# A change to a kernel

A Trainium2 kernel in Tile. Each change is traced through the code before it is run; then its result is given, and at the end why.

## The inputs

From the reference program:

~~~python
kernel_name = 'mk_perceiver_d1_seqx_r2_a373e8'
~~~

The reference program's inputs, by name, type and shape:

~~~text
x: float32 [8, 64, 512]
ctx_1024: float32 [8, 1601, 512]
mask_BxS2_if0: int32 [8, 1601]
L0_xattn_Wk: float32 [512, 512]
L0_xattn_bk: float32 [512]
L0_xattn_Wv: float32 [512, 512]
L0_xattn_bv: float32 [512]
L0_xattn_Wq: float32 [512, 512]
L0_xattn_bq: float32 [512]
L0_xattn_Woff: float32 [80, 512]
L0_xattn_boff: float32 [80]
L0_xattn_Wo: float32 [512, 512]
L0_xattn_bo: float32 [512]
L0_attn_log_A: float32 [512]
L0_attn_W_B: float32 [512, 512]
L0_attn_b_B: float32 [512]
L0_attn_W_C: float32 [512, 512]
L0_attn_b_C: float32 [512]
L0_attn_W_D: float32 [512, 512]
L0_attn_b_D: float32 [512]
L0_attn_log_dt: float32 [1]
L0_ffn_router_weight: float32 [16, 512]
L0_ffn_router_bias: float32 [16]
L0_ffn_w_gate: float32 [16, 256, 512]
L0_ffn_w_up: float32 [16, 256, 512]
L0_ffn_w_down: float32 [16, 512, 256]
~~~

## The kernel

This version passes the check below. Parts that the changes do not touch are left out, as marked.

~~~python
import math
from contextlib import ExitStack, contextmanager
import ml_dtypes
import numpy as np
import concourse.bass as bass
import concourse.bacc as bacc
import concourse.tile as tile
from concourse import mybir
from concourse.bass_utils import run_bass_kernel_spmd
from concourse.masks import make_identity
from concourse._compat import with_exitstack
F32 = mybir.dt.float32
F32R = mybir.dt.float32r
BF16 = mybir.dt.bfloat16
F16 = mybir.dt.float16
I32 = mybir.dt.int32
U32 = mybir.dt.uint32
AF = mybir.ActivationFunctionType
ALU = mybir.AluOpType
AX = mybir.AxisListType
PSUM = bass.MemoryType.PSUM
P = 128
B, Q, D = 8, 64, 512
T = B * Q
H, HD, NK = 16, 32, 5
S = 1601
NC = D // P
NT = T // P
HT = T // 2
E, I = 16, 256
LO_POS, HI_POS = 96, 1569
NQ = NK * Q
BLOCKS = [3, 3, 3, 2, 2, 2] + [1] * 4 + [0] * 6
ORDER = [0, 6, 1, 7, 2, 8, 3, 9, 4, 5]
UNITS = [r for r in ORDER for _ in range(BLOCKS[r])]
NU = len(UNITS)
FEW = [10, 11, 12, 13]
CAP = 32
VP = 5
WAT = 7
ROWS = "AAPAPAPA", "APAPADDA"
KVAT = [0, 1, 2, 3, 5, 7]
PS = 3, 2
FEWAT = [3, 6, 10, 13]
NM = NU + len(FEW)
NOVER = 15
MAGIC = 12582912.0
NBLK = 13
class Work:
    def __init__(self, nc):
        self.nc = nc
    def split(self, hi, lo, src, lo_eng=None, hi_eng=None):
        nc = self.nc
        if hi_eng is None:
            self.hi = nc.scalar.copy(hi, src)
        else:
            self.hi = hi_eng.tensor_copy(hi, src)
        return (lo_eng or nc.vector).tensor_tensor(lo, src, hi, ALU.subtract)
    def mm3(self, out, lh, rh, steps, more_follow=False):
        n = len(steps)
        for i, k in enumerate(steps):
            lhi, llo = lh(k)
            rhi, rlo = rh(k)
            last = i == n - 1 and not more_follow
            self.nc.tensor.matmul(out, lhi, rlo, start=(i == 0), stop=False)
            self.nc.tensor.matmul(out, lhi, rhi, start=False, stop=False)
            mm = self.nc.tensor.matmul(out, llo, rhi, start=False, stop=last)
        return mm
def layernorms(nc, pool, xs, outs, tag, centred=None):
    V = nc.vector
    n = len(xs)
    mv = pool.tile([P, n, 2], F32, name=f"bmv{tag}", tag=f"bmv{n}")
    for i, x in enumerate(xs):
        st = pool.tile([P, 6], F32, name=f"bst{tag}{i}", tag="bst")
        V.bn_stats(st, x)
        V.bn_aggr(mv[:, i], st)
    if centred:
        for i, x in enumerate(xs):
            V.tensor_scalar(outs[i], x, mv[:, i, 0:1], None, ALU.subtract)
            centred(i, outs[i])
    ve = pool.tile([P, n], F32, name=f"ve{tag}", tag=f"ve{n}")
    V.tensor_scalar(ve, mv[:, :, 1], 1e-5, None, ALU.add)
    xh = pool.tile([P, n], F32, name=f"xh{tag}", tag=f"xh{n}")
    V.tensor_scalar(xh, ve, -0.5, None, ALU.mult)
    sh = pool.tile([P, n], I32, name=f"sh{tag}", tag=f"sh{n}")
    V.tensor_scalar(sh, ve.bitcast(I32), 1, None, ALU.arith_shift_right)
    y = pool.tile([P, n], F32, name=f"y{tag}", tag=f"y{n}")
    V.tensor_scalar(y.bitcast(I32), sh, -1.0, 1597463007.0, ALU.mult, ALU.add)
    t = pool.tile([P, n], F32, name=f"t{tag}", tag=f"t{n}")
    for _ in range(3):
        if n == 1:
            V.scalar_tensor_tensor(t, y, y, xh, ALU.mult, ALU.mult)
        else:
            V.tensor_tensor(t, y, y, ALU.mult)
            V.tensor_tensor(t, t, xh, ALU.mult)
        V.scalar_tensor_tensor(y, t, 1.5, y, ALU.add, ALU.mult)
    if not centred:
        for i, x in enumerate(xs):
            last = V.tensor_scalar(outs[i], x, mv[:, i, 0:1], y[:, i:i + 1], ALU.subtract, ALU.mult)
        return last
    return y
@with_exitstack
def tile_perceiver(ctx: ExitStack, tc: tile.TileContext, a, out, dbg=None):
    nc = tc.nc
    wk = Work(nc)
    dbg = dbg or {}
    V = nc.vector
    const = ctx.enter_context(tc.tile_pool(name="const", bufs=1))
    ident = const.tile([P, P], F32, name="ident")
    make_identity(nc, ident)
    xv = a["x"].rearrange("(t p) d -> p t d", p=P)
    cones = const.tile([P, 120], F32, name="cones")
    V.memset(cones, 1.0)
    farflag = const.tile([1, 1], I32, name="farflag")
    small = ctx.enter_context(tc.tile_pool(name="small", bufs=4))
    dram = ctx.enter_context(tc.tile_pool(name="dram", bufs=1, space=bass.MemoryType.DRAM))
    xn2d = dram.tile([T, D], F32, name="xn2d")
    ixd = dram.tile([NT, 2, 80, Q], F32, name="ixd")
    pools = {}
    def psum(stack, w, n):
        if w:
            pools["w"] = stack.enter_context(tc.tile_pool(name="psW", bufs=w, space=PSUM))
        pools["n"] = stack.enter_context(tc.tile_pool(name="psN", bufs=n, space=PSUM))
    def wide(nm):
        return pools["w"].tile([P, 1024], F32, name=nm, tag="w")
    def narrow(nm):
        return pools["n"].tile([P, 512], F32, name=nm, tag="n")
    def after(first, second):
        tc.add_manual_dep(second.ins, first.ins.name, mybir.DependencyInfo(
            mybir.DependencyClass.NoSync, mybir.DependencyReason.DATA), reason="order")
    @contextmanager
    def in_order(*engines):
        bb = nc.cur_bb.bb
        n = len(bb.instructions)
        yield
        prev = {}
        for i in bb.instructions[n:]:
            if i.engine in engines:
                if i.engine in prev:
                    tc.add_manual_dep(i, prev[i.engine], mybir.DependencyInfo(
                        mybir.DependencyClass.NoSync, mybir.DependencyReason.DATA), reason="order")
                prev[i.engine] = i.name
    def transposed(xn, hi, lo, tt, nm):
        ps = narrow(f"tr{nm}")
        for c in range(NC):
            nc.tensor.transpose(ps[:, c * P:(c + 1) * P], xn[:, c * P:(c + 1) * P], ident)
        v = ps.rearrange("p (c t) -> p c t", c=NC)
        return wk.split(hi[:, :, tt * P:(tt + 1) * P], lo[:, :, tt * P:(tt + 1) * P], v)
    def route_constants():
        c = {}
        for nm, sh, dtp in (("rbR", [P, E], F32), ("c_iota", [P, P], F32), ("c_tri", [P, 2, P], BF16),
                            ("c_jlt", [P, 4, 4], F32), ("c_ntok", [P, NT], F32), ("c_tok", [P, NT], F32),
                            ("c_idx", [P, P], F16), ("c_shift", [CAP, 4, P], BF16), ("c_few", [E, P], BF16),
                            ("c_rev", [1, E], BF16), ("c_c16", [P, P], BF16), ("c_rk", [E, 2, P], BF16),
                            ("c_ecol", [E, 1], BF16)):
            c[nm] = rt.tile(sh, dtp, name=nm)
            nc.sync.dma_start(c[nm], a[nm])
        return c
    rt = ctx.enter_context(tc.tile_pool(name="rt", bufs=1))
    pools["r"] = rt
    lg = rt.tile([P, NT, E], F32, name="lg")
    NK4 = NT * 4
    def r_(shape, nm, dtp=F32):
        return pools["r"].tile([P] + shape, dtp, name=nm, tag=nm)
    def route_half(h, rs, before=None):
        if h == 0:
            rs.update(rows=[], sc=r_([NT, E], "scs"), ch=r_([NT, 4, 4], "ch"), oh=r_([NT, 4, E], "oh", BF16),
                      msk=r_([NT, E], "msk", BF16), jblk=r_([NT, E], "jblk"), rank=r_([NT, E], "rank", BF16),
                      posk=r_([NT, 4], "posk"), R=r_([NK4, P], "R", F16))
        sc, ch, oh, msk, jblk, rank, posk = (rs[k] for k in ("sc", "ch", "oh", "msk", "jblk", "rank", "posk"))
        iot, tri = rs["c_iota"], rs["c_tri"]
        n2 = slice(2 * h, 2 * h + 2)
        def f_(shape, nm, dtp=F32):
            return rt.tile([P] + shape, dtp, name=f"{nm}{h}", tag=f"{nm}{h}")
        nc.scalar.activation(sc[:, n2], lg[:, n2], AF.Sigmoid)
        V.tensor_tensor(ch[:, n2].rearrange("p t g i -> p t (g i)"), sc[:, n2],
                        rs["rbR"][:, None, :].to_broadcast([P, 2, E]), ALU.add)
        chg = ch[:, n2].rearrange("p t g i -> p (t g) i")
        mx2 = f_([8, 2], "mx2")
        s3 = f_([8, 3], "s3")
        V.tensor_tensor(mx2, chg[:, :, 0:4:2], chg[:, :, 1:4:2], ALU.max)
        V.tensor_tensor(s3[:, :, 0:2], chg[:, :, 0:4:2], chg[:, :, 1:4:2], ALU.add)
        V.tensor_tensor(s3[:, :, 2:3], mx2[:, :, 0:1], mx2[:, :, 1:2], ALU.add)
        gs = f_([2, 4], "gs")
        V.tensor_reduce(gs.rearrange("p t g -> p (t g)"), s3, axis=AX.X, op=ALU.max)
        sh = [P, 2, 4, 4]
        gi = gs[:, :, :, None].to_broadcast(sh)
        gj = gs[:, :, None, :].to_broadcast(sh)
        c1 = f_([2, 4, 4], "c1")
        c2 = f_([2, 4, 4], "c2")
        V.tensor_tensor(c2, gj, gi, ALU.is_equal)
        V.tensor_tensor(c1, gj, gi, ALU.is_gt)
        V.tensor_tensor(c2, c2, rs["c_jlt"][:, None].to_broadcast(sh), ALU.mult)
        V.tensor_tensor(c1, c1, c2, ALU.add)
        rk = f_([8], "rk")
        V.tensor_reduce(rk, c1.rearrange("p t i j -> p (t i) j"), axis=AX.X, op=ALU.add)
        V.tensor_scalar(rk, rk, 2.0, -1.0e9, ALU.is_ge, ALU.mult)
        V.tensor_tensor(chg, chg, rk[:, :, None].to_broadcast([P, 8, 4]), ALU.add)
        m8 = f_([2, 8], "m8")
        i8 = f_([2, 8], "i8", U32)
        for t in range(2):
            V.max_with_indices(m8[:, t], i8[:, t], ch[:, 2 * h + t].rearrange("p g i -> p (g i)"))
        idf = f_([2, 4], "idf")
        V.tensor_copy(idf, i8[:, :, 0:4])
        sh = [P, 8, E]
        V.tensor_tensor(oh[:, n2].rearrange("p t k e -> p (t k) e"), iot[:, None, 0:E].to_broadcast(sh),
                        idf.rearrange("p t k -> p (t k)")[:, :, None].to_broadcast(sh), ALU.is_equal)
        with nc.allow_low_precision(reason="sums of four numbers 0 or 1 with at most one 1"):
            V.tensor_reduce(msk[:, n2], oh[:, n2].rearrange("p t k e -> p t e k"), axis=AX.X, op=ALU.add)
        pr = narrow(f"rank{h}")
        for t in range(2 * h, 2 * h + 2):
            o_ = pr[:, (t % 2) * E:(t % 2 + 1) * E]
            mm = nc.tensor.matmul(o_, tri[:, 0], msk[:, t], start=True, stop=(t == 0))
            if before:
                after(before, mm)
            for s_ in range(t):
                nc.tensor.matmul(o_, tri[:, 1], msk[:, s_], start=False, stop=(s_ == t - 1))
        rs[f"pr{h}"] = pr
    def route_places(h, rs):
        oh, jblk, rank, posk, R = (rs[k] for k in ("oh", "jblk", "rank", "posk", "R"))
        n2 = slice(2 * h, 2 * h + 2)
        prv = rs[f"pr{h}"][:, :2 * E].rearrange("p (t e) -> p t e", t=2)
        V.tensor_scalar(jblk[:, n2], prv, 1.0 / 128.0, -63.5 / 128.0, ALU.mult, ALU.add)
        V.tensor_scalar(jblk[:, n2], jblk[:, n2], MAGIC, -MAGIC, ALU.add, ALU.add)
        V.scalar_tensor_tensor(rank[:, n2], jblk[:, n2], -128.0, prv, ALU.mult, ALU.add)
        tmp = rt.tile([P, 2, 4, E], BF16, name=f"tmp{h}", tag=f"tmp{h}")
        V.tensor_tensor(tmp, oh[:, n2], rank[:, n2, None, :].to_broadcast([P, 2, 4, E]), ALU.mult)
        V.tensor_reduce(posk[:, n2], tmp, axis=AX.X, op=ALU.add)
        npk = rt.tile([P, 2, 4], F32, name=f"npk{h}", tag=f"npk{h}")
        V.tensor_scalar(npk, posk[:, n2], -1.0, None, ALU.mult)
        for i in range(8):
            t, k = 2 * h + i // 4, i % 4
            if ROWS[h][i] == "A":
                far = rt.tile([P, P], F16, name=f"far{h}{i}", tag=f"far{i % 2}")
                nc.scalar.activation(far, rs["c_idx"], AF.Abs, bias=npk[:, i // 4, k:k + 1])
                rs["act"] = nc.scalar.activation(R[:, 4 * t + k], far, AF.Relu, bias=rs["c_tok"][:, t:t + 1],
                                                 scale=rs["c_ntok"][:, t:t + 1])
            else:
                def row(eng, o, p_, t):
                    return eng.tensor_scalar(o, rs["c_idx"], p_, rs["c_tok"][:, t:t + 1], ALU.is_equal, ALU.mult)
                args = R[:, 4 * t + k], posk[:, t, k:k + 1], t
                if ROWS[h][i] == "D":
                    rs["rows"].append(lambda a=args: row(V, *a))
                else:
                    row(nc.gpsimd, *args)
    def route_order(rs):
        msk, iot, tri = (rs[k] for k in ("msk", "c_iota", "c_tri"))
        pk = wide("key")
        one = tri[0:1, 1]
        for t in range(NT):
            nc.tensor.matmul(pk[:, :E], rs["c_c16"], msk[:, t], start=(t == 0), stop=False)
        nc.tensor.matmul(pk[:, :E], one, rs["c_rev"], start=False, stop=True)
        for t in range(NT):
            nc.tensor.matmul(pk[:E, E:E + 1], msk[:, t], rs["c_c16"][:, 0:1], start=(t == 0), stop=False)
        nc.tensor.matmul(pk[:E, E:E + 1], rs["c_rev"], one[:, 0:1], start=False, stop=True)
        key = rt.tile([E, E + 1], F32, name="key", tag="key")
        V.tensor_copy(key, pk[:E, :E + 1])
        GT = rt.tile([E, E], BF16, name="GT", tag="GT")
        V.tensor_scalar(GT, key[:, :E], key[:, E:E + 1], None, ALU.is_lt)
        po = wide("order")
        nc.tensor.matmul(po[:E, :E], tri[:E, 1, :E], GT, start=True, stop=True)
        nc.tensor.matmul(po[:E, E:E + 1], GT, tri[:E, 1, 0:1], start=True, stop=True)
        OT = rt.tile([E, E], BF16, name="OT", tag="OT")
        V.tensor_scalar(OT, po[:E, :E], rs["c_tok"][:E, 0:1], -1.0, ALU.subtract, ALU.is_equal)
        OF = rt.tile([E, E], BF16, name="OF", tag="OF")
        V.scalar_tensor_tensor(OF, key[:, :E], 16.0 * (CAP + 1), OT, ALU.is_lt, ALU.mult)
        rc = rt.tile([E, 1], F32, name="rc", tag="rc")
        V.tensor_copy(rc, po[:E, E:E + 1])
        Oc = rt.tile([E, E], BF16, name="Oc", tag="Oc")
        V.tensor_scalar(Oc, iot[:E, :E], rc, None, ALU.is_equal)
        pb = narrow("tb")
        nc.tensor.matmul(pb[:, E:2 * E], rs["c_rk"][:, 1], OT, start=True, stop=True)
        nc.tensor.matmul(pb[:, :E], rs["c_rk"][:, 0], OT, start=True, stop=False)
        nc.tensor.matmul(pb[:, :E], rs["c_few"], OF, start=False, stop=True)
        nc.tensor.matmul(pb[0:1, 2 * E:3 * E], rs["c_ecol"], Oc, start=True, stop=True)
        eri = rt.tile([1, E], I32, name="eri", tag="eri")
        rs["copy"] = V.tensor_copy(eri, pb[0:1, 2 * E:3 * E])
        rs.update(pb=pb, eri=eri, pk=pk)
    def chosen(rs, un, n, nm):
        tmp = r_([NT, 4, E], "tmp", BF16)
        unk = r_([NK4], "unk")
        V.tensor_tensor(tmp, rs["oh"], un[:, :, None, :].to_broadcast([P, NT, 4, E]), ALU.mult)
        V.tensor_reduce(unk, tmp.rearrange("p t k e -> p (t k) e"), axis=AX.X, op=ALU.add)
        UO = r_([NK4, n], f"UO{nm}", F16)
        sh = [P, NK4, n]
        V.tensor_tensor(UO, rs["c_idx"][:, None, 1:n + 1].to_broadcast(sh), unk[:, :, None].to_broadcast(sh),
                        ALU.is_equal)
        return UO
    def slot_tokens(rs, UO, n):
        pt = narrow("slots")
        for i in range(NK4):
            nc.tensor.matmul(pt[:, :n], rs["R"][:, i], UO[:, i], start=(i == 0), stop=(i == NK4 - 1))
        return pt
    def slot_weights(rs, UO, n, nm, before=None, behind=None):
        sh = [P, NK4, n]
        VW = r_([NK4, 3, n], f"VW{nm}", BF16)
        for i in range(3):
            vw = V.tensor_tensor(VW[:, :, i], UO, rs["wp"][:, i, :, None].to_broadcast(sh), ALU.mult)
            if behind:
                after(behind, vw)
        pw = narrow(f"slotw{nm}")
        for i in range(NK4):
            mm = nc.tensor.matmul(pw[:, :3 * n], rs["R1"][:, i], VW[:, i].rearrange("p v u -> p (v u)"),
                                  start=(i == 0), stop=(i == NK4 - 1))
            if i == 0 and before:
                after(before, mm)
        s3 = r_([3, n], f"s3{nm}")
        V.tensor_copy(s3.rearrange("p v u -> p (v u)"), pw[:, :3 * n])
        return s3
    def summed(s3, sw):
        V.tensor_tensor(sw, s3[:, 0], s3[:, 1], ALU.add)
        V.tensor_tensor(sw, sw, s3[:, 2], ALU.add)
    def scatter_places(tok, sidx, emp):
        V.tensor_scalar(emp, tok, 0.5, 4096.0, ALU.is_lt, ALU.mult)
        return V.scalar_tensor_tensor(sidx, tok, -1.0, emp, ALU.add, ALU.add)
    def route_units(rs):
        pb, jblk = rs["pb"], rs["jblk"]
        tbp = pb[:, :2 * E].rearrange("p (i e) -> p i e", i=2)
        un, inm = r_([NT, E], "un", BF16), r_([NT, E], "inm", BF16)
        shE = [P, NT, E]
        first = [V.tensor_tensor(inm, jblk, tbp[:, 0, None, :].to_broadcast(shE), ALU.is_lt),
                 V.tensor_tensor(un, jblk, tbp[:, 1, None, :].to_broadcast(shE), ALU.add),
                 V.tensor_tensor(un, un, inm, ALU.mult)]
        for op, row in zip(first[1:], rs["rows"]):
            after(op, row())
        UO = chosen(rs, un, NM, "m")
        pt = slot_tokens(rs, UO, NM)
        gidx = r_([NU + 1], "gidx", I32)
        last = V.tensor_scalar(gidx[:, :NU], pt[:, :NU], -1.0, 0.0, ALU.add, ALU.max)
        tok = r_([NM], "tok")
        after(last, V.tensor_copy(tok, pt[:, :NM]))
        tb, cnt = r_([2, E], "tb"), r_([E], "cnt")
        after(last, V.tensor_copy(tb, tbp))
        after(last, V.tensor_copy(cnt, rs["pk"][:, :E]))
        rs.update(cnt=cnt, gidx=gidx, UO=UO, tok=tok, tb=tb, last=last)
    def route_weights(rs, early, behind, before):
        oh, sc, UO, R, tok = (rs[k] for k in ("oh", "sc", "UO", "R", "tok"))
        sidx, sw = rs["sidx"], rs["sw"]
        scatter_places(tok[:, :NU], sidx[:, :NU], r_([NU], "emp"))
        R1 = r_([NK4, P], "R1", BF16)
        after(early, V.tensor_scalar(R1, R, 1.0, None, ALU.min))
        tmp = r_([NT, 4, E], "tmpw")
        after(early, V.tensor_tensor(tmp, oh, sc[:, :, None, :].to_broadcast([P, NT, 4, E]), ALU.mult))
        wts = r_([NT, 4], "wts")
        wtf = wts.rearrange("p t k -> p (t k)")
        V.tensor_reduce(wtf, tmp.rearrange("p t k e -> p (t k) e"), axis=AX.X, op=ALU.add)
        wsum = r_([NT], "wsum")
        V.tensor_reduce(wsum, wts, axis=AX.X, op=ALU.add)
        V.tensor_scalar(wsum, wsum, 1e-20, None, ALU.add)
        V.reciprocal(wsum, wsum)
        V.tensor_tensor(wts, wts, wsum[:, :, None].to_broadcast([P, NT, 4]), ALU.mult)
        V.tensor_scalar(wts, wts, 2.5, None, ALU.mult)
        wp = r_([3, NK4], "wp", BF16)
        w1 = r_([NK4], "w1")
        V.tensor_copy(wp[:, 0], wtf)
        V.tensor_tensor(w1, wtf, wp[:, 0], ALU.subtract)
        V.tensor_copy(wp[:, 1], w1)
        V.tensor_tensor(wp[:, 2], w1, wp[:, 1], ALU.subtract)
        rs.update(wp=wp, R1=R1)
        s3 = slot_weights(rs, UO, NM, "m", before, behind)
        summed(s3[:, :, :NU], sw[:, :NU])
        rs["s3"] = s3
    def route_few(rs):
        tok, gidx, sidx, sw, s3 = (rs[k] for k in ("tok", "gidx", "sidx", "sw", "s3"))
        nf = len(FEW)
        few = rt.tile([CAP, 5, nf], BF16, name="few", tag="few")
        hund = rt.tile([CAP, nf], F32, name="hund", tag="hund")
        tf = tok[:CAP, NU:NM]
        V.tensor_scalar(hund, tf, 1.0 / 16.0, -0.46875, ALU.mult, ALU.add)
        V.tensor_scalar(hund, hund, MAGIC, -MAGIC, ALU.add, ALU.add)
        V.tensor_scalar(few[:, 0], hund, 16.0, None, ALU.mult)
        V.scalar_tensor_tensor(few[:, 1], hund, -16.0, tf, ALU.mult, ALU.add)
        V.tensor_copy(few[:, 2:], s3[:CAP, :, NU:NM])
        pf = narrow("few")
        for g in range(nf):
            nc.tensor.matmul(pf[:, :5], rs["c_shift"][:, g], few[:, :, g], start=(g == 0), stop=(g == nf - 1))
        f5 = r_([5], "f5")
        V.tensor_copy(f5, pf[:, :5])
        tfew = r_([1], "tfew")
        V.tensor_tensor(tfew, f5[:, 0:1], f5[:, 1:2], ALU.add)
        V.tensor_scalar(gidx[:, NU:], tfew, -1.0, 0.0, ALU.add, ALU.max)
        scatter_places(tfew, sidx[:, NU:], r_([1], "empf"))
        summed(f5[:, 2:, None], sw[:, NU:])
        blk = r_([E], "blk")
        V.tensor_scalar(blk, rs["cnt"], 1.0 / 2048.0, 0.49245, ALU.mult, ALU.add)
        V.tensor_scalar(blk, blk, MAGIC, -MAGIC, ALU.add, ALU.add)
        over = r_([E], "over")
        V.tensor_tensor(over, blk, rs["tb"][:, 0], ALU.subtract)
        V.tensor_scalar(over, over, 0.0, None, ALU.max)
        oend = r_([E], "oend")
        V.tensor_tensor_scan(oend, rs["c_tri"][:, 1, :E], over, 0.0, ALU.mult, ALU.add)
        nov = rt.tile([1, 1], I32, name="nov", tag="nov")
        V.tensor_copy(nov, oend[0:1, E - 1:E])
        rs.update(over=over, oend=oend, nov=nov)
    def route_beyond(rs):
        jblk, tb, over, oend, iot = (rs[k] for k in ("jblk", "tb", "over", "oend", "c_iota"))
        ob = r_([E], "ob")
        V.tensor_tensor(ob, oend, over, ALU.subtract)
        V.scalar_tensor_tensor(ob, ob, 1.0, tb[:, 0], ALU.add, ALU.subtract)
        un, inm = r_([NT, E], "un", BF16), r_([NT, E], "inm", BF16)
        shE = [P, NT, E]
        V.tensor_tensor(inm, jblk, tb[:, 0, None, :].to_broadcast(shE), ALU.is_ge)
        V.tensor_tensor(un, jblk, ob[:, None, :].to_broadcast(shE), ALU.add)
        V.tensor_tensor(un, un, inm, ALU.mult)
        UO = chosen(rs, un, NOVER, "o")
        tok = r_([NOVER], "toko")
        V.tensor_copy(tok, slot_tokens(rs, UO, NOVER)[:, :NOVER])
        gidx, sidx, emp, sw = (r_([NOVER], f"{n}o", d) for n, d in (("gidx", I32), ("sidx", I32), ("emp", F32),
                                                                    ("sw", F32)))
        V.tensor_scalar(gidx, tok, -1.0, 0.0, ALU.add, ALU.max)
        scatter_places(tok, sidx, emp)
        summed(slot_weights(rs, UO, NOVER, "o"), sw)
        ex1 = r_([NOVER, E], "ex1")
        V.tensor_tensor(ex1, oend[:, None, :].to_broadcast([P, NOVER, E]),
                        iot[:, 0:NOVER, None].to_broadcast([P, NOVER, E]), ALU.is_le)
        exf = r_([NOVER], "exf")
        V.tensor_reduce(exf, ex1, axis=AX.X, op=ALU.add)
        exi = r_([NOVER], "exi", I32)
        V.tensor_scalar(exi, exf, 15.0, None, ALU.min)
        return gidx, sidx, sw, exi
    def layers(general, rs):
        xs = ExitStack()
        psum(xs, *PS)
        xp = xs.enter_context(tc.tile_pool(name="xp", bufs=1))
        w8 = xs.enter_context(tc.tile_pool(name="w8", bufs=2))
        rawp = xs.enter_context(tc.tile_pool(name="rawp", bufs=2))
        def load_raw(nm, shape, pieces=2, behind=None):
            raw = rawp.tile(shape, F32, name=f"{nm}r", tag="raw")
            n = shape[1] // pieces
            for i in range(pieces):
                cs = slice(i * n, (i + 1) * n)
                ld = nc.sync.dma_start(raw[:, cs], a[nm][:, cs])
                if behind:
                    after(behind, ld)
            return raw
        def split_raw(nm, raw, pool, tag=None, engs=(nc.gpsimd, nc.gpsimd), behind=None):
            shape = list(raw.shape)
            hi = pool.tile(shape, F32R, name=f"{nm}h", tag=f"{tag or nm + 'h'}")
            lo = pool.tile(shape, F32R, name=f"{nm}l", tag=f"{tag or nm + 'l'}")
            n = shape[1] // len(engs)
            for i, eng in enumerate(engs):
                cs = slice(i * n, (i + 1) * n)
                wk.split(hi[:, cs], lo[:, cs], raw[:, cs], lo_eng=eng)
                if behind:
                    after(behind, wk.hi)
            return hi, lo
        def load(nm, shape, pool, dtp=F32):
            t_ = pool.tile(shape, dtp, name=nm)
            nc.sync.dma_start(t_, a[nm])
            return t_
        ap_ = xs.enter_context(tc.tile_pool(name="ap", bufs=4 if general else 6))
        kvp = xs.enter_context(tc.tile_pool(name="kvp", bufs=4))
        crp = xs.enter_context(tc.tile_pool(name="crp", bufs=2))
        x1 = xp.tile([P, NT, D], F32, name="x1")
        qT = xp.tile([P, NC, T], F32, name="qT")
        flags = xp.tile([80, 2], F32, name="flags")
        kv, ctxs, wts, st = {}, {}, {}, {}
        def load_rows(b, src=None):
            cr = crp.tile([P, NC, P], F32, name=f"cr{b}", tag="cr")
            nc.sync.dma_start(cr, a["ctxw"][b] if src is None else src)
            kv[b] = kvp.tile([P, 2, D], F32, name=f"kv{b}", tag="kv")
            return cr
        def load_ctx(b, cr=None, lo_eng=nc.gpsimd):
            cr = cr or load_rows(b)
            chl = crp.tile([P, 2, NC, P], F32R, name=f"chl{b}", tag="chl")
            wk.split(chl[:, 0], chl[:, 1], cr, lo_eng=lo_eng)
            ctxs[b] = chl
        def project_kv(b, j, psum=narrow, cs=range(NC)):
            chl = ctxs[b]
            wh, wl = wts["kv"[j]]
            if cs[0] == 0:
                st["kv", b, j] = psum(f"kvp{b}{j}")[:, :D]
            ps = st["kv", b, j]
            for c in cs:
                nc.tensor.matmul(ps, chl[:, 0, c], wl[:, c], start=(c == 0), stop=False)
                nc.tensor.matmul(ps, chl[:, 0, c], wh[:, c], start=False, stop=False)
                nc.tensor.matmul(ps, chl[:, 1, c], wh[:, c], start=False, stop=(c == NC - 1))
            if cs[-1] == NC - 1:
                V.tensor_tensor(kv[b][:, j], ps, bkv[:, j], ALU.add)
        with ExitStack() as es:
            ep = es.enter_context(tc.tile_pool(name="ep", bufs=1))
            ip = es.enter_context(tc.tile_pool(name="ip", bufs=2))
            for t in range(2):
                nc.sync.dma_start(x1[:, t, :], xv[:, t, :])
            crs = {}
            if not general:
                crs[0] = load_rows(0)
            wkr = rawp.tile([P, NC, D], F32, name="WkTr", tag="raw")
            for c in range(2):
                nc.sync.dma_start(wkr[:, c], a["WkT"][:, c])
            wqr = load_raw("WqT", [P, NC, D], 4)
            for c in range(2, 4):
                nc.sync.dma_start(wkr[:, c], a["WkT"][:, c])
            bkv = xp.tile([P, 2, D], F32, name="bkv", tag="bkv")
            nc.sync.dma_start(bkv[:, 0], a["bkv"][:, 0])
            for t in range(2, 4):
                nc.sync.dma_start(x1[:, t, :], xv[:, t, :])
            bq = load("bqT", [P, NC], ep)
            mk = load("maskT", [P, 13, B], ep, I32)
            boff = load("boff", [80, 2], ep)
            woffr = load("WoffT", [P, NC, 80], ep)
            loc = load("c_loc", [80, Q], ep)
            if not general:
                crs[1] = load_rows(1)
            npos = load("c_npos", [P, 1], xp)
            nc.sync.dma_start(bkv[:, 1], a["bkv"][:, 1])
            Lf = ep.tile([80, B, Q], F32, name="Lf")
            Lif = ep.tile([80, B, Q], F32, name="Lif")
            def two_parts(nm):
                return [ap_.tile([P, NC, HT], F32R, name=f"{nm}{x}", tag="A") for x in "hl"]
            def lengths():
                mf = ep.tile([P, 13, B], F32, name="mf")
                V.tensor_scalar(mf, mk, -1.0, 1.0, ALU.mult, ALU.add)
                ml = ep.tile([P, B], F32, name="ml")
                V.tensor_reduce(ml, mf.rearrange("p j b -> p b j"), axis=AX.X, op=ALU.add)
                lps = narrow("lps")
                nc.tensor.matmul(lps[:80, :B], cones[:, :80], ml, start=True, stop=True)
                L = ep.tile([80, B], F32, name="L")
                V.tensor_scalar(L, lps[:80, :B], -1.0, None, ALU.add)
                V.tensor_copy(Lf, L[:, :, None].to_broadcast([80, B, Q]))
                Li = ep.tile([80, B], F32, name="Li")
                V.reciprocal(Li, L)
                V.tensor_copy(Lif, Li[:, :, None].to_broadcast([80, B, Q]))
            xn, xnhl = {}, {}
            def q_norm(h):
                for tt in range(2):
                    xn[h, tt] = ip.tile([P, D], F32, name=f"xn{2 * h + tt}", tag=f"xn{tt}")
                    layernorms(nc, small, [x1[:, 2 * h + tt, :]], [xn[h, tt]], f"a{2 * h + tt}")
            def q_turn(h):
                xnhl[h] = two_parts(f"xn{h}")
                for tt in range(2):
                    transposed(xn[h, tt], *xnhl[h], tt, f"a{2 * h + tt}")
                st["xh"] = wk.hi
# ... lines 534 to 552 left out
            def places(h, qTh, qTl):
# ... lines 554 to 556 left out
                ix = ap_.tile([P, 20 * Q], F32, name=f"ix{h}", tag="A")
# ... lines 558 to 579 left out
            def k0(cs):
                if general:
                    return
                if cs[0] == 0:
                    st["k0"] = wide("kvp00")[:, :D]
                for c in cs:
                    nc.tensor.matmul(st["k0"], crs[0][:, c], wkr[:, c], start=(c == 0), stop=(c == NC - 1))
                if cs[-1] == NC - 1:
                    V.tensor_tensor(kv[0][:, 0], st["k0"], bkv[:, 0], ALU.add)
# ... lines 589 to 620 left out
        vp = xs.enter_context(tc.tile_pool(name="vp", bufs=VP))
        qp = xs.enter_context(tc.tile_pool(name="qp", bufs=2))
        lp = xs.enter_context(tc.tile_pool(name="lp", bufs=1))
        wself = load_raw("c_wsel", [P, 8, P], 1)
        wsel = lp.tile([P, 8, P], F32R, name="wsel")
# ... lines 626 to 628 left out
        def row_weights(t, q4, minus_pos):
            A = []
            for bb in range(2):
                A.append(ap_.tile([P, 20, Q], F32, name=f"A{t}{q4}{bb}", tag="A"))
                Af = A[bb].rearrange("p i q -> p (i q)")
                src = ixd[t, bb, q4 * 20:(q4 + 1) * 20].rearrange("(o k) q -> o (k q)", o=1)
                st["ld", t * 4 + q4] = nc.sync.dma_start(Af, src.to_broadcast([P, 20 * Q]))
                nc.scalar.activation(Af, Af, AF.Abs, bias=minus_pos)
                V.tensor_scalar(Af, Af, -1.0, 0.0, ALU.add, ALU.min)
            return A
        def sample(t, q4, j, A):
            ps = wide(f"s{t}{q4}{j}").rearrange("p (b n) -> p b n", b=2)[:, :, :NQ]
            for bb in range(2):
                for hh in range(4):
                    col = (q4 * 4 + hh) * HD
                    nc.tensor.matmul(ps[hh * 32:(hh + 1) * 32, bb],
                                     kv[2 * t + bb][:, j, col:col + HD],
                                     A[bb][:, hh * 5:(hh + 1) * 5], start=True, stop=True,
                                     tile_position=(0, hh * 32))
            return ps
        def product(t, q4, pk):
            pr = qp.tile([P, 2, NQ], F32, name=f"pr{t}{q4}", tag="pr")
            qv = qT[:, q4, t * P:(t + 1) * P].rearrange("p (b q) -> p b q", b=2)
            V.tensor_tensor(pr.rearrange("p b (k q) -> p b k q", k=NK),
                            pk.rearrange("p b (k q) -> p b k q", k=NK),
                            qv[:, :, None, :].to_broadcast([P, 2, NK, Q]), ALU.mult)
            return pr
        def score(q4, prs, scp):
            for qq, pr in ((q4 - 1, prs[0]), (q4, prs[1])):
                for bb in range(2):
                    g = bb * 2 + qq % 2
                    nc.tensor.matmul(scp[g * 32:(g + 1) * 32, :NQ],
                                     ssel[:, 28 - 4 * (qq // 2):60 - 4 * (qq // 2)], pr[:, bb],
                                     start=(qq < 2), stop=(qq >= 2), tile_position=(0, g * 32))
        def softmax(t, scp):
            sv = scp[:, :NQ].rearrange("p (k q) -> p k q", k=NK)
            mn = small.tile([P, Q], F32, name=f"mn{t}", tag="mn")
            V.tensor_reduce(mn, sv.rearrange("p k q -> p q k"), axis=AX.X,
                            op=ALU.min)
            ex = qp.tile([P, NK, Q], F32, name=f"ex{t}", tag="ex")
            V.tensor_tensor(ex, sv, mn[:, None, :].to_broadcast([P, NK, Q]), ALU.subtract)
            nc.scalar.activation(ex, ex, AF.Exp, scale=-0.5 / math.sqrt(HD))
            sm = small.tile([P, Q], F32, name=f"sm{t}", tag="sm")
            V.tensor_reduce(sm, ex.rearrange("p k q -> p q k"), axis=AX.X, op=ALU.add)
            rc = small.tile([P, Q], F32, name=f"rc{t}", tag="rc")
# ... lines 674 to 676 left out
            ah = qp.tile([P, NQ], F32R, name=f"ah{t}", tag="ah", bufs=1)
            al_ = qp.tile([P, NQ], F32R, name=f"al{t}", tag="al", bufs=1)
            wk.split(ah, al_, ex.rearrange("p k q -> p (k q)"))
            return ah, al_
        def weigh(t, q4, at, svq, cT):
# ... lines 682 to 686 left out
            pm = qp.tile([P, 2, NQ], F32, name=f"pm{t}{q4}", tag="pm")
# ... lines 688 to 694 left out
        def new_cT(t):
            return lp.tile([P, NC, P], F32, name=f"cT{t}", tag="cT")
        def output(t, cT):
            cTh = lp.tile([P, NC, P], F32R, name=f"cTh{t}", tag="cTh")
            cTl = lp.tile([P, NC, P], F32R, name=f"cTl{t}", tag="cTl")
            wk.split(cTh, cTl, cT)
            po = narrow(f"wo{t}")
            last = wk.mm3(po, lambda c: (cTh[:, c, :], cTl[:, c, :]),
                          lambda c: (wo[0][:, c, :], wo[1][:, c, :]), range(NC))
            V.tensor_tensor(x1[:, t, :], po, x1[:, t, :], ALU.add)
            return last
# ... lines 706 to 708 left out
        bsum = xp.tile([P, D], F32, name="bsum")
        dt = xp.tile([P, 1], F32, name="dt")
        def ss_constants():
            nc.scalar.activation(dt, scol[:, 8:9], AF.Exp)
            abar = small.tile([P, NC], F32, name="abar", tag="abar")
# ... lines 714 to 716 left out
            am = st["am"] = xp.tile([P, NC, HT], F32, name="am", tag="bkv")
# ... lines 718 to 721 left out
            bd = crp.tile([P, D], F32, name="bd", tag="cr")
# ... lines 723 to 725 left out
        def ss_weights(i):
# ... lines 727 to 732 left out
            else:
                ssw["c"] = [], []
                for i in range(2):
                    for p_ in ssw["c"]:
                        p_.append(ap_.tile([P, 2, D], F32R, name=f"WC{i}{'hl'[p_ is ssw['c'][1]]}", tag="A"))
                    wk.split(ssw["c"][0][i], ssw["c"][1][i], ssw["raw"][:, 2 * i:2 * i + 2],
                             lo_eng=(nc.gpsimd, V)[i])
        def ss_in(t):
            h, tt = divmod(t, 2)
            if tt == 0:
                st[h] = [kvp.tile([P, NC, HT], F32R, name=f"sx{p_}{h}", tag="kv") for p_ in "hl"]
            xn = crp.tile([P, D], F32, name=f"sxn{t}", tag="cr")
            st["sxn", t] = layernorms(nc, small, [x1[:, t, :]], [xn], f"s{t}")
            transposed(xn, *st[h], tt, f"s{t}")
            nc.gpsimd.tensor_tensor(x1[:, t, :], x1[:, t, :], bsum, ALU.add)
        def ss_state(h, c2):
            if c2 == 0:
                st[h] += [crp.tile([P, NC, HT], F32, name=f"{n}{h}", tag="chl") for n in ("bu", "xsc")]
                xs_ = rawp.tile([P, 2, NC, HT], F32R, name=f"xs{h}", tag="raw")
# ... lines 752 to 780 left out
        def ss_add(t, behind=None):
            add = V.tensor_tensor(x1[:, t, :], x1[:, t, :], st["y", t], ALU.add)
            if behind:
                after(behind, add)
        def ff_in(t):
            nc.sync.dma_start(out[t * P:(t + 1) * P, :], x1[:, t, :])
            xc = crp.tile([P, D], F32, name=f"fxc{t}", tag="cr")
            def turn(i, xc):
                pt = narrow(f"ftr{t}")
                for c in range(NC):
                    nc.tensor.transpose(pt[:, c * P:(c + 1) * P], xc[:, c * P:(c + 1) * P], ident)
                fT = st["f", t] = qp.tile([P, NC, P], F32, name=f"fT{t}", tag="pr")
                cp = nc.scalar.copy(fT.rearrange("p c t -> p (c t)"), pt)
                if t == 3:
                    after(cp, st["fxn", 2])
            rstd = st["rstd", t] = layernorms(nc, small, [x1[:, t, :]], [xc], f"f{t}", turn)
            xn = qp.tile([P, D], F32, name=f"fxn{t}", tag="pm")
            st["fxn", t] = nc.scalar.activation(xn, xc, AF.Copy, scale=rstd)
            nc.sync.dma_start(xn2d[t * P:(t + 1) * P, :], xn)
        def logits(t):
            pl = st["y", t][:, :E]
            for c in range(NC):
                mm = nc.tensor.matmul(pl, st["f", t][:, c], wr[:, c], start=(c == 0), stop=(c == NC - 1))
            V.tensor_scalar(lg[:, t], pl, st["rstd", t], None, ALU.mult)
            return mm
        if not general:
            steps = [(t, q4) for t in range(NT) for q4 in range(4)]
            n = len(steps)
            A = {0: row_weights(0, 0, npos), 1: row_weights(0, 1, npos)}
            svs, prs, scps, att, cTs = {}, {}, {}, {}, {}
            early, more = {}, {}
            def at(d, i, f, *args):
                d.setdefault(i, []).append(lambda: f(*args))
# ... lines 814 to 825 left out
            for i in range(n + 5):
                if i + 2 < n:
                    A[i + 2] = row_weights(*steps[i + 2], npos)
                if i < n:
# ... lines 830 to 835 left out
                    svs[i] = vp.tile([P, 2, NQ], F32, name=f"svq{t}{q4}", tag="svq")
# ... lines 837 to 861 left out
        else:
            for t in range(NT):
                acc = lp.tile([P, 2, 4, 2, NQ], F32, name=f"acc{t}", tag="acc")
                V.memset(acc, 0.0)
                with tc.For_i(0, NBLK, 1) as i:
                    far = qp.tile([P, 1], F32, name=f"far{t}", tag="far")
                    nc.sync.dma_start(far, a["c_pos"][bass.ds(i, 1)].rearrange("o p w -> p (o w)"))
                    for b in (2 * t, 2 * t + 1):
                        load_ctx(b, load_rows(b, a["ctxg"][b, bass.ds(i, 1)].rearrange("o p c t -> p (o c) t")))
                        for j in range(2):
                            project_kv(b, j)
                    for q4 in range(4):
                        A = row_weights(t, q4, far)
# ... lines 875 to 897 left out
        if not general:
            fm = small.tile([80, 1], F32, name="flagm", tag="flagm")
# ... lines 900 to 935 left out
    def experts(general, rs):
# ... lines 937 to 939 left out
        pools["r"] = ms.enter_context(tc.tile_pool(name="rm", bufs=1))
        er2 = rt.tile([1, E], I32, name="er2", tag="er2")
        erf = [rt.tile([1, 1], I32, name=f"erf{g}", tag=f"erf{g}") for g in range(4)]
        rs.update(sidx=r_([NU + 1], "sidx", I32), sw=r_([NU + 1], "sw"))
        mr = ms.enter_context(tc.tile_pool(name="mr", bufs=2))
        mg = ms.enter_context(tc.tile_pool(name="mg", bufs=2))
        mx = ms.enter_context(tc.tile_pool(name="mx", bufs=3))
        mq = ms.enter_context(tc.tile_pool(name="mq", bufs=1))
        NW = (NC + 2) * D
        first_idx = rs["eri"][0:1, 0:1]
        class Weights:
            def __init__(self, nm, idx):
                self.nm, self.idx, self.adds = f"{nm}{g_}", idx, []
            def source(self, idx=None):
                e = nc.values_load(self.idx if idx is None else idx, engines=[mybir.EngineType.SP], min_val=0, max_val=15,
                                   skip_runtime_bounds_check_because="an expert's number")
                return a["moe"][bass.ds(e, 1)].rearrange("o p w -> p (o w)")
            def load(self):
                src = self.source()
                self.raw = []
                for p_ in range(3):
                    if p_ == 2 and self.idx is first_idx:
                        er1 = rt.tile([1, 1], I32, name="er1", tag="er1")
                        after(rs["last"], V.tensor_copy(er1, first_idx))
                        src = self.source(er1[0:1, 0:1])
                    r = mr.tile([P, 1024], F32, name=f"mr{self.nm}{p_}", tag=f"mr{p_}")
                    nc.sync.dma_start(r, src[:, p_ * 1024:(p_ + 1) * 1024])
                    self.raw.append(r)
            def split(self, part, behind=None):
                if part == 0:
                    self.hi, self.lo = ([mg.tile([P, 1024], F32R, name=f"m{x}{self.nm}{p_}", tag=f"m{x}{p_}")
                                         for p_ in range(3)] for x in "hl")
                for cs in (slice(0, D), slice(D, 2 * D)):
                    s_ = wk.split(self.hi[part][:, cs], self.lo[part][:, cs], self.raw[part][:, cs])
                    if behind:
                        after(behind, wk.hi)
                    if self.idx is first_idx:
                        after(rs["last"], s_)
                if self.idx is first_idx:
                    if part == 0:
                        after(s_, V.tensor_copy(er2, rs["eri"]))
            def part(self, k):
                cs = slice(k % 2 * D, (k % 2 + 1) * D)
                return self.hi[k // 2][:, cs], self.lo[k // 2][:, cs]
        class Whole(Weights):
            def load(self):
                src = self.source()
                self.raw = mq.tile([P, NW], F32, name=f"mq{self.nm}", tag=f"mq{self.nm}")
                for p_ in range(3):
                    cs = slice(p_ * 1024, (p_ + 1) * 1024)
                    nc.sync.dma_start(self.raw[:, cs], src[:, cs])
        class Unit:
            def __init__(self, nm, w, gidx, sidx, sw):
                self.nm, self.w, self.gidx, self.sidx, self.sw = f"{nm}{g_}", w, gidx, sidx, sw
            def gather(self):
                self.xg = mx.tile([P, D], F32, name=f"xg{self.nm}", tag="xg", bufs=5)
                nc.gpsimd.indirect_dma_start(
                    out=self.xg, out_offset=None, in_=xn2d,
                    in_offset=bass.IndirectOffsetOnAxis(ap=self.gidx, axis=0))
            def rows(self):
                self.xh = mx.tile([P, NC, P], F32R, name=f"mxh{self.nm}", tag="mxh")
                self.xl = mx.tile([P, NC, P], F32R, name=f"mxl{self.nm}", tag="mxl")
                self.xr = transposed(self.xg, self.xh, self.xl, 0, f"m{self.nm}")
            def gate_up(self, half):
                w = self.w
                if half == 0:
                    self.pg = narrow(f"pg{self.nm}")
                for c in (2 * half, 2 * half + 1):
                    gh, gl = w.part(c)
                    nc.tensor.matmul(self.pg, self.xh[:, c], gl, start=(c == 0), stop=False)
                    nc.tensor.matmul(self.pg, self.xh[:, c], gh, start=False, stop=False)
                    self.gu = nc.tensor.matmul(self.pg, self.xl[:, c], gh, start=False, stop=(c == NC - 1))
            def act(self):
                self.hs = mx.tile([P, I], F32, name=f"hs{self.nm}", tag="hs")
                self.silu = nc.scalar.activation(self.hs, self.pg[:, :I], AF.Silu)
                self.hu = V.tensor_tensor(self.hs, self.hs, self.pg[:, I:], ALU.mult)
            def turned(self):
                ph = narrow(f"ph{self.nm}")
                for c in range(2):
                    nc.tensor.transpose(ph[:, c * P:(c + 1) * P], self.hs[:, c * P:(c + 1) * P], ident)
                return ph[:, :I]
            def turn(self):
                self.hh = mx.tile([P, I], F32R, name=f"hh{self.nm}", tag="hh")
                self.hl = mx.tile([P, I], F32R, name=f"hl{self.nm}", tag="hl")
                wk.split(self.hh, self.hl, self.turned())
            def down(self):
                w = self.w
                self.py = narrow(f"py{self.nm}")
                wk.mm3(self.py, lambda c: (self.hh[:, c * P:(c + 1) * P], self.hl[:, c * P:(c + 1) * P]),
                       lambda c: w.part(NC + c), range(2))
            def store(self):
                y = mx.tile([P, D], F32, name=f"y{self.nm}", tag="y")
                nc.scalar.activation(y, self.py, AF.Copy, scale=self.sw)
                add = nc.gpsimd.indirect_dma_start(
                    out=out, out_offset=bass.IndirectOffsetOnAxis(ap=self.sidx, axis=0),
                    in_=y, in_offset=None, compute_op=ALU.add, bounds_check=T - 1, oob_is_err=False)
                adds = self.w.adds if isinstance(self.w, Weights) else []
                for other in adds:
                    tc.declare_no_dep(add.ins, other, reason="different rows")
                adds.append(add.ins)
        class Shared(Unit):
            def quads(self, ps, lhs, k0, kn):
                for k in kn:
                    for g in range(4):
                        gs = slice(g * CAP, (g + 1) * CAP)
                        nc.tensor.matmul(ps[gs, :], lhs[:, k - k0, gs], self.w[g].raw[:, k * D:(k + 1) * D],
                                         start=(k == k0), stop=(k == k0 + lhs.shape[1] - 1),
                                         tile_position=(0, g * CAP))
            def rows(self):
                ps = narrow(f"tr{self.nm}")
                for c in range(NC):
                    nc.tensor.transpose(ps[:, c * P:(c + 1) * P], self.xg[:, c * P:(c + 1) * P], ident)
                self.xT = mx.tile([P, NC, P], F32, name=f"mxT{self.nm}", tag="mxh")
                nc.scalar.copy(self.xT.rearrange("p c t -> p (c t)"), ps)
            def gate_up(self, half):
                if half == 0:
                    self.pg = narrow(f"pg{self.nm}")
                self.quads(self.pg, self.xT, 0, (2 * half, 2 * half + 1))
            def turn(self):
                self.hT = mx.tile([P, 2, P], F32, name=f"mhT{self.nm}", tag="hh")
                nc.scalar.copy(self.hT.rearrange("p c t -> p (c t)"), self.turned())
            def down(self):
                self.py = narrow(f"py{self.nm}")
                self.quads(self.py, self.hT, NC, (NC, NC + 1))
        def run_units(U, hooks={}):
            n = len(U)
            ws, first = [], {}
            for i, un in enumerate(U):
                if isinstance(un.w, Weights) and un.w not in ws:
                    first[i] = len(ws)
                    ws.append(un.w)
            def do(i, f, *args):
                if 0 <= i < n:
                    getattr(U[i], f)(*args)
            def wdo(i, f, *args):
                if i in first:
                    getattr(ws[first[i]], f)(*args)
            def wload(k):
                if k < len(ws):
                    ws[k].load()
            LEAD = 1
            wload(LEAD - 1)
            for i in range(-5, n + 3):
# ... lines 1083 to 1088 left out
                do(i, "gate_up", 1)
                do(i + 2, "rows")
                do(i - 1, "down")
                do(i - 2, "store")
                for p_ in range(3):
                    wdo(i + 2, "split", p_, U[i - 1].silu if 0 < i <= n and p_ == 2 else None)
                if i + 2 in first:
                    wload(first[i + 2] + LEAD)
        after(rs["act"], nc.scalar.activation(rt.tile([1, 1], F32, name="silu", tag="silu"), cones[0:1, 0:1], AF.Silu))
        gidx, sidx, sw = rs["gidx"], rs["sidx"], rs["sw"]
        rw = {r: Weights(f"r{r}", first_idx if r == 0 else er2[0:1, r:r + 1]) for r in ORDER}
        fw = [Whole(f"f{g}", erf[g][0:1, 0:1]) for g, r in enumerate(FEW)]
        def at(u):
            return gidx[:, u:u + 1], sidx[:, u:u + 1], sw[:, u:u + 1]
        units = [Unit(u, rw[r], *at(u)) for u, r in enumerate(UNITS)]
        units.insert(NU - 1, Shared("f", fw, *at(NU)))
        def load_few(g):
            def f(u):
                after(u.hu, V.tensor_copy(erf[g], rs["eri"][0:1, FEW[g]:FEW[g] + 1]))
                fw[g].load()
            return f
        hooks = {i: load_few(g) for g, i in enumerate(FEWAT)}
        hooks[2] = lambda u: route_weights(rs, units[1].xr, units[0].hu, u.gu)
        hooks[4] = lambda u: route_few(rs)
        with in_order(mybir.EngineType.PE):
            run_units(units, hooks)
        def over_units(by, x0, x1_):
            gi, si, sw_, exi = by
            run_units([Unit(f"x{x}", Weights(f"x{x}", exi[0:1, x:x + 1]), gi[:, x:x + 1], si[:, x:x + 1],
                            sw_[:, x:x + 1]) for x in range(x0, x1_)])
# ... lines 1119 to 1130 left out
        ms.close()
        pools["r"] = rt
    state = {}
    layers(False, state)
# ... lines 1135 to 1140 left out
def layout(x, ctx_1024, mask_BxS2_if0, **w):
# ... lines 1142 to 1144 left out
    def lhs(m):
        n, k = m.shape
        return np.ascontiguousarray(m.T.reshape(k // P, P, n).transpose(1, 0, 2))
    def percol(v):
        return np.ascontiguousarray(v.reshape(-1, P).T)
# ... lines 1150 to 1206 left out
    d["c_c16"] = np.full((P, P), 16.0, f).astype(bf16)
    first = [1 + (UNITS + FEW).index(r) if r in UNITS + FEW else 0 for r in range(E)]
    rk = np.stack([np.array(BLOCKS, f), np.array(first, f)], axis=1)
    d["c_rk"] = np.ascontiguousarray(np.broadcast_to(rk[:, :, None], (E, 2, P))).astype(bf16)
    d["c_ecol"] = np.arange(E, dtype=f)[:, None].astype(bf16)
# ... lines 1212 to 1226 left out
def kernel(**inputs):
    arrays = layout(**inputs)
    nc = bacc.Bacc("TRN2", target_bir_lowering=False, num_devices=1)
    aps = {n: nc.dram_tensor(n, v.shape, mybir.dt.from_np(v.dtype), kind="ExternalInput").ap()
           for n, v in arrays.items()}
    out = nc.dram_tensor("out", (T, D), F32, kind="ExternalOutput").ap()
    with tile.TileContext(nc, schedule_with_timeline_sim=True) as tc:
        tile_perceiver(tc, aps, out)
    r = run_bass_kernel_spmd(nc, [arrays], core_ids=[0])
    return np.asarray(r.results[0]["out"]).reshape(B, Q, D)
~~~

## The check

Each version is built for the chip and then run in the instruction-level simulator with its race detector on. The run must end, and the outputs must be finite and agree with the reference within bounds. A version can fail by a data race, a semaphore race, a deadlock, NaN or inf, wrong values, a read of memory that it has not written, or a refusal by the build. The simulator fills memory that was never written with NaN and refuses most reads of bytes that still belong to an earlier tile. Tile gives a tile its slot at its first write; tiles of one tag take their slots in the order in which the code first writes them, while other ready work may be reordered; a deadlock over slots is found when the kernel is built. The race detector takes semaphore waits and drains, with what follows from them, as order. Queue order serves between TensorE's matmuls and transposes, except in the row-tile case below; on another engine it does not order a compute instruction's write after an earlier compute instruction's read, whatever the distance. It also counts as data races, when nothing orders them, two engines on one PSUM bank and 32-partition quadrant, reads included; two matmuls from different row tiles of one tiling mode into one bank and quadrant; and two Pool instructions in which different Q7 cores both read or both write the same 16 partitions, the cores being counted from each operand's start partition. A wait on an engine's compute instruction covers its earlier compute instructions. Most reads of SBUF or PSUM bytes last written under another tensor's name are refused, padding included.

## Change 1, to the kernel above

~~~diff
--- before.py
+++ after.py
@@ -38,7 +38,7 @@
 CAP = 32
 VP = 5
 WAT = 7
-ROWS = "AAPAPAPA", "APAPADDA"
+ROWS = "AAPAPAPA", "APAPADDD"
 KVAT = [0, 1, 2, 3, 5, 7]
 PS = 3, 2
 FEWAT = [3, 6, 10, 13]
@@ -231,7 +231,7 @@
         for i in range(8):
             t, k = 2 * h + i // 4, i % 4
             if ROWS[h][i] == "A":
-                far = rt.tile([P, P], F16, name=f"far{h}{i}", tag=f"far{i % 2}")
+                far = rt.tile([P, P], F16, name=f"far{h}{i}", tag=f"far{ROWS[h][:i].count('A') % 2}")
                 nc.scalar.activation(far, rs["c_idx"], AF.Abs, bias=npk[:, i // 4, k:k + 1])
                 rs["act"] = nc.scalar.activation(R[:, 4 * t + k], far, AF.Relu, bias=rs["c_tok"][:, t:t + 1],
                                                  scale=rs["c_ntok"][:, t:t + 1])
~~~

### Trace

1. Hunks in order.
 - `ROWS[1]`: `"APAPADDA"` becomes `"APAPADDD"`. For h=1, i=7 this moves the row from the ScalarE branch to the deferred VectorE branch. It touches `R[:, 15]`, `rs["rows"]` and `rs["act"]`.
 - The tag of `far` changes from `far{i % 2}` to `far{ROWS[h][:i].count('A') % 2}`. It touches the two [P, P] F16 slots `far0` and `far1` in pool `rt`, bufs=1.

2. Far slots, by hand.
 - For h=0, "AAPAPAPA" has A at 0, 1, 3, 5, 7, with counts before of 0, 1, 2, 3, 4, so the tags are far0, far1, far0, far1, far0.
 - For h=1, A stands at 0, 2, 4, so the tags are far0, far1, far0.
 - The old tags for h=0 were 0, 1, 1, 1, 1. The set of tags is still {far0, far1}, each 256 bytes per partition, so space does not grow.

3. Can reuse of a far slot deadlock or race? Each `far` is written by `activation(far, rs["c_idx"], AF.Abs, ...)` and read only by the next line, `activation(R[:, 4 * t + k], far, AF.Relu, ...)`. Both are ScalarE instructions, and no earlier `far` is read after a later one of its tag is written. The release of the old tile depends only on the Relu already traced, and Tile inserts the semaphores. This closes.

4. `rs["act"]`: is it still set to an instruction? In h=1 the last A is i=4, t=3, k=0, which writes `R[:, 12]`. `after(rs["act"], nc.scalar.activation(... AF.Silu))` takes that instruction. Its edge orders the dummy Silu behind the last Abs/Relu row, and no ScalarE row comes later. This closes.

5. Row writers of half 1, with `t, k = 2 * h + i // 4, i % 4`:
 - i=0 A writes R 8; i=1 P writes R 9; i=2 A writes R 10; i=3 P writes R 11.
 - i=4 A writes R 12; i=5 is D rather than P only if the string says so. The characters are A, P, A, P, A, D, D, D, so i=5, 6, 7 are all D.
 - The D rows are t=3 with k=1, 2, 3, which are R 13, 14 and 15.
 - Each D only does `rs["rows"].append(lambda a=args: row(V, *a))`. Nothing is issued in `route_places`.
 - Half 0 has no D, and `rs.update(rows=[], ...)` starts the list empty. Afterwards `len(rs["rows"])` is 3, where it was 2.

6. Are the operands of a VectorE row 15 legal? `row` would issue `tensor_scalar` from `c_idx` (F16) with the [P,1] scalars `posk[:, 3, 3:4]` and `c_tok[:, 3:4]`, both F32 as one dtype and all in SBUF. The form equals that of R 13 and 14. It is legal if it is issued.

7. Who issues the closures? The printed consumer is `for op, row in zip(first[1:], rs["rows"]): after(op, row())`. `first` holds three instructions (the `inm` compare, the `un` add, the `un` multiply), so `first[1:]` has two.
 - Trip 1: op = the add, row = R 13.
 - Trip 2: op = the multiply, row = R 14.
 - `zip` then stops because its first argument is exhausted. The third closure, R 15, is never called.
 Before the change there were two closures and two ops, so the counts matched.

8. Does anything else write `R[:, 15]`? `R=r_([NK4, P], "R", F16)` is allocated with no memset. Its printed writers are the Relu, the Pool `row`, and the deferred `row(V, ...)`, and none covers 15 now. `R1` is computed from `R`, not into it. The callers of `route_places` and `route_units` lie in left-out lines, and no printed line uses `rs["rows"]` again.

9. Who reads it? `route_units` calls `slot_tokens(rs, UO, NM)`, which loops i = 0..15 with `nc.tensor.matmul(pt[:, :n], rs["R"][:, i], UO[:, i], ...)`. The trip i=15 takes the stationary operand `R[:, 15]`, 256 bytes per partition that nothing has written. Pool `rt` is open for the whole kernel and tag `R` has its own bufs=1 slot, so no earlier tile lies there. The bytes are the simulator's NaN fill.
 Later, `V.tensor_scalar(R1, R, 1.0, None, ALU.min)` reads the whole of R as well. If execution went on, NaN times 0 in the matmul would spoil every slot in `pt` and then the gather indices.

10. Could the tracker refuse the build? R as a tile has been written in other rows, so its slot exists. The missing slice only lacks a dependency. No cycle arises, since each `after` edge runs from an already traced VectorE instruction to a later one.

11. Weighing. The changed far tags and `rs["act"]` are sound. The certain fault, on every schedule, is the third deferred row dropped by `zip`, leaving `R[:, 15]` unwritten when the sixteenth matmul of `slot_tokens` reads it. NaN further on (E) is the consequence of that read, which comes first. The forecast is a failure as a read of memory that was never written.

Verdict before the run: it reads memory that it has not written, or goes out of bounds (chance of passing: 3 in 100).

### Result

The version read memory that it had not written, or went out of bounds.

~~~text
RuntimeError: Attempt to read data for sbuf tensor R_2182 (id: 347) accessed memory that's uninitialized
~~~

## Trying a fix

Step 7 of the trace found it: R_2182 is the tile `R`, and its unwritten part is `R[:, 15]`, whose closure the two-item `first[1:]` drops in `zip`. A repair must issue all three deferred rows; the whole of `first` supplies exactly three anchors and keeps the interleaving.

~~~diff
--- before.py
+++ after.py
@@ -322,5 +322,5 @@
                  V.tensor_tensor(un, jblk, tbp[:, 1, None, :].to_broadcast(shE), ALU.add),
                  V.tensor_tensor(un, un, inm, ALU.mult)]
-        for op, row in zip(first[1:], rs["rows"]):
+        for op, row in zip(first, rs["rows"]):
             after(op, row())
         UO = chosen(rs, un, NM, "m")
~~~

Three anchors now meet three closures, so `R[:, 13]`, `R[:, 14]` and `R[:, 15]` are all written before `slot_tokens` reads them. The operands have the form of the two old rows. Each edge runs from an already traced VectorE instruction to a later one, so no cycle arises, and no tile is added. The remaining risk is a different schedule exposing a race or slot conflict that the early stop hid, which seems small. Chance of passing: 92 in 100.

The patched version passed the check.

The run confirms that issuing all three closures cures the fault and that the shifted anchors bring no new failure; it was not run on a chip. Both hunks of the change stay, though neither was tested alone. Rows 13 and 14 are now anchored one VectorE instruction earlier than before, at the `inm` compare and the `un` add. `zip` still stops at three, so a fourth D row would again be dropped without a word.

## Why change 1 failed

The deciding rule, that `zip` ends at its shorter argument, is Python's and applies in the code. Before the change "APAPADDA" gave two D rows for the two ops of `first[1:]`, and the ScalarE branch wrote row 15. A chip would be harmed too (not run): row 15 would hold whatever bytes lay there, and the fourth choices of the last 128 tokens would be looked up through them.

The trace in hindsight. The forecast was right. Step 7 decided it, by counting three closures against two ops; steps 8 and 9 found no other writer of `R[:, 15]` and a reader at i=15. Step 8 noted that callers lie in left-out lines; the result is in line with nothing there writing the row. The patched version leaves the far tags alone and passes, which settles steps 3 and 4 for the check. Which instruction read first, as step 9 has it, follows from the code: `R1` is ordered behind `units[1].xr`, which needs the gather indices made from `pt`.

To carry over. When a change to a schedule string or table sends more work into a deferred list, count the list against whatever it is zipped with: surplus closures are dropped silently, and each one may be the only writer of its slice.
